# A change to a kernel

A Trainium2 kernel in Tile for eight cores. Each change is traced through the code before it is run; then its result is given, and at the end why.

## The inputs

From the reference program:

~~~python
kernel_name = 'mk_flamingo_gated_d1_seqx_r8_03339c'
~~~

The reference program's inputs, by name, type and shape, before any split over the cores:

~~~text
x: bfloat16 [4, 256, 128]
ctx_768: bfloat16 [4, 512, 96]
g_xattn: bfloat16 [1]
g_ffn: bfloat16 [1]
L0_xattn_Wq: bfloat16 [128, 128]
L0_xattn_bq: bfloat16 [128]
L0_xattn_Wk: bfloat16 [96, 128]
L0_xattn_bk: bfloat16 [128]
L0_xattn_Wv: bfloat16 [96, 128]
L0_xattn_bv: bfloat16 [128]
L0_ffn_norm1_w: bfloat16 [128]
L0_ffn_norm2_w: bfloat16 [128]
L0_ffn_wq: bfloat16 [128, 128]
L0_ffn_wk: bfloat16 [128, 128]
L0_ffn_wv: bfloat16 [128, 128]
L0_ffn_wo: bfloat16 [128, 128]
L0_ffn_router_w: bfloat16 [128, 8]
L0_ffn_sh_gate: bfloat16 [128, 256]
L0_ffn_sh_up: bfloat16 [128, 256]
L0_ffn_sh_down: bfloat16 [256, 128]
L0_ffn_e_gate: bfloat16 [8, 128, 256]
L0_ffn_e_up: bfloat16 [8, 128, 256]
L0_ffn_e_down: bfloat16 [8, 256, 128]
~~~

## The kernel

This version passes the check below. Parts that the changes do not touch are left out, as marked.

~~~python
import concourse.bass as bass
from concourse import mybir
from concourse.masks import make_identity
BF = mybir.dt.bfloat16
F32 = mybir.dt.float32
ALU = mybir.AluOpType
ACTF = mybir.ActivationFunctionType
AX = mybir.AxisListType
ENG = mybir.EngineType
LNEXP = "natural_log_exp_and_others"
SILU = "silu_and_others"
Z_LO, Z_HI = 1e-24, 1e30
NEED = 18 * 1024
EPS_HI, EPS_LO = 0.01129150390625, 2.2172927856445312e-05
def input_shard_spec():
    pair = ("core_a", "core_b")
    return {"x": (pair, None, None), "ctx_768": (pair, None, None)}
def kernel(tc, ins, outs):
    nc = tc.nc
    out = outs[0]
    x, ctx = ins["x"], ins["ctx_768"]
    W = {k[3:]: v for k, v in ins.items() if k.startswith("L0_")}
    with tc.sbuf_pool(name="sb", bufs=1) as sb, tc.psum_pool(name="ps", bufs=7) as ps, tc.psum_pool(name="pd", bufs=1) as pd:
        def psum(shape, dt=F32):
            return ps.tile(shape, dt, name="pst", tag="ps")
        def T(shape, dt, name):
            return sb.tile(shape, dt, name=name)
        def load(name, shape, src, eng=nc.sync):
            t = T(shape, BF, name)
            eng.dma_start(out=t[:], in_=src)
            return t
        def col(name, w, eng=nc.gpsimd):
            return load(name, [128, 1], w.rearrange("(p o) -> p o", o=1), eng)
        def row(w):
            return w.rearrange("(o p) -> o p", o=1)
        with tc.manual_schedule(engines={ENG.Pool, ENG.SP, ENG.DVE, ENG.Activation}):
# ... lines 37 to 84 left out
            nc.vector.memset(cn[:], 0.0)
            onec = T([128, 1], BF, "onec")
            nc.vector.memset(onec[:], 1.0)
        half = nc.partition_id() % 2
        def wt(kind, e):
            if e == 0:
                return (shg[:], shu[:], shd[:])[kind]
            return (eg[:, e - 1, :], eu[:, e - 1, :], ed[:, e - 1])[kind]
        def ln_exp(name, src, bias, n, scale=1.0, TT=T):
            a = TT([128, n], F32, name + "_l")
            nc.scalar.activation(a[:], src, ACTF.Ln, bias=bias[:], scale=scale)
            r = TT([128, n], F32, name)
            e = nc.scalar.activation(r[:], a[:], ACTF.Exp, scale=-0.5)
            return r, e
        wqd = wqm[:].rearrange("p i r -> p (i r)")[:, 0:512].rearrange("p (i c) -> p i c", i=4)
        n1f = T([128, 1], F32, "n1f")
        n1q = T([128, 1], F32, "n1q")
        n2f = T([128, 1], F32, "n2f")
# ... lines 103 to 105 left out
        tgx = T([128, 1], F32, "tgx")
        tgf = T([128, 1], F32, "tgf")
        kT = T([128, 512], BF, "kT")
        qT = T([128, 256], BF, "qT")
        cT = T([96, 512], BF, "cT")
        def small_weights():
            nc.gpsimd.tensor_copy(n1f[:], n1[:])
            nc.gpsimd.tensor_scalar(n1q[:], n1[:], 8.0 ** -0.5, None, ALU.mult)
            nc.gpsimd.tensor_scalar(wks[:], wk[:], n1f[:], None, ALU.mult)
            for i in range(4):
                nc.gpsimd.tensor_scalar(wqd[:, i, :].rearrange("p (j r) -> p j r", r=32)[:, :, 8 * i:8 * i + 8],
                                        wq[:].rearrange("p (j r) -> p j r", r=32)[:, :, 8 * i:8 * i + 8], n1q[:], None, ALU.mult)
            nc.gpsimd.tensor_scalar(wvs[:], wv[:], n1f[:], None, ALU.mult)
        dm = pd.tile([128, 512], F32, name="dm")
        def warm(n, w=1):
            while n > 0:
                k = min(n, w)
                nc.tensor.matmul(dm[:, 0:128 * k], wz[:, 0:128], wz[:, 0:128 * k], start=True, stop=True)
                n -= k
        def tanh_exp(name, g):
            a = T([128, 1], F32, name + "_e")
            nc.scalar.activation(a[:], g[:], ACTF.Exp, scale=2.0)
            return a
        def tanh_col(name, a, dst):
            b = T([128, 1], F32, name + "_p")
            nc.vector.tensor_scalar(b[:], a[:], 1.0, None, ALU.add)
            c = T([128, 1], F32, name + "_r")
            nc.vector.reciprocal(c[:], b[:])
            nc.vector.tensor_scalar(dst[:], c[:], -2.0, 1.0, ALU.mult, ALU.add)
        def gather(res, cn):
            every = T([128, 8, 128], BF, "every")
            counts = T([128, 8, 2], BF, "counts")
            with tc.collective(replica_groups=[list(range(8))], shared_outs=[every[:], counts[:]], sems=1) as cc:
                (recv,) = cc.sems
                cc.remote_dma_broadcast_einops(counts[:], cn[:], remote_sem=recv, repeat="R p f -> S p R f")
                cc.remote_dma_broadcast_einops(every[:], res[:], remote_sem=recv, repeat="R p f -> S p R f")
                cc.wait_inc(recv, 32, acquire=[every[:], counts[:]])
            nc.sync.dma_start(out=out.rearrange("b (p t) d -> p b (t d)", t=2),
                              in_=every[:].rearrange("p (b t) f -> p b (t f)", t=2))
            return counts
        def fast():
            nc.tensor.matmul(dm[:, 0:128], wz[:, 0:128], wz[:, bass.ds(half * 128, 128)], start=True, stop=True)
            warm(12, 4)
            ctp = psum([96, 4, 128], BF)
            for c in range(4):
                nc.tensor.transpose(ctp[:, c, :], cs[:, c, :], ident[:])
            warm(2)
            st = T([128, 2, 6], F32, "st")
            mv = T([128, 2, 2], F32, "mv")
# ... lines 155 to 165 left out
            kp = [psum([128, 256]) for c in range(2)]
            def keys(c):
                nc.tensor.matmul(kp[c][:], Wk[:], cT[:, c * 256:(c + 1) * 256], start=True, stop=True)
            for c in range(2):
# ... lines 170 to 176 left out
            vp = psum([128, 4, 128])
            def values(c):
                nc.tensor.matmul(vp[:, c, :], cT[:, c * 128:(c + 1) * 128], Wv[:], start=True, stop=True)
            for t in range(2):
# ... lines 181 to 192 left out
            for c in range(2):
                nc.scalar.copy(kT[:, c * 256:(c + 1) * 256], kp[c][:])
            for c in range(4):
                values(c)
            nc.vector.tensor_scalar(qT[:, 0:128], qp[0][:], bq[:], 128.0 ** -0.5, ALU.add, ALU.mult)
            nc.vector.tensor_scalar(qT[:, 128:256], qp[1][:], bq[:], 128.0 ** -0.5, ALU.add, ALU.mult)
            nc.gpsimd.tensor_scalar(tgx[:], tg2[:], -2.0, 1.0, ALU.mult, ALU.add)
            nc.gpsimd.tensor_scalar(bvt[:], bvb[:], tgx[:], None, ALU.mult)
            small_weights()
            PT = T([128, 2, 4, 128], BF, "PT")
            ss = [psum([128, 4, 128]) for t in range(2)]
            for t in range(2):
                for c in range(4):
                    nc.tensor.matmul(ss[t][:, c, :], kT[:, c * 128:(c + 1) * 128], qT[:, t * 128:(t + 1) * 128], start=True, stop=True)
                nc.scalar.activation(PT[:, t], ss[t][:], ACTF.Exp)
            nc.vector.scalar_tensor_tensor(vx[:, :, 0:128], vp[:], tgx[:], bvt[:].rearrange("p (o d) -> p o d", o=1).to_broadcast([128, 4, 128]), ALU.mult, ALU.add)
            warm(4)
            os_ = [psum([128, 129]) for t in range(2)]
            for t in range(2):
                for c in range(4):
                    nc.tensor.matmul(os_[t][:], PT[:, t, c, :], vx[:, c, :], start=c == 0, stop=c == 3)
            warm(34, 2)
            tgfe = tanh_exp("tgf", gf)
            x2 = T([128, 2, 128], F32, "x2")
            zs = T([128, 18], F32, "zs")
            st2 = T([128, 2, 6], F32, "st2")
            mv2 = T([128, 2, 2], F32, "mv2")
            rs = [T([128, 1], F32, f"rs{t}") for t in range(2)]
            h = T([128, 2, 128], BF, "h")
            hT = T([128, 256], BF, "hT")
            r23 = [None, None]
            nc.vector.reciprocal(rs[0][:], os_[0][:, 128:129])
            nc.vector.scalar_tensor_tensor(x2[:, 0, :], os_[0][:, 0:128], rs[0][:], xs[:, 0, :], ALU.mult, ALU.add)
            nc.vector.reciprocal(rs[1][:], os_[1][:, 128:129])
            nc.vector.bn_stats(st2[:, 0, :], x2[:, 0, :])
            nc.vector.scalar_tensor_tensor(x2[:, 1, :], os_[1][:, 0:128], rs[1][:], xs[:, 1, :], ALU.mult, ALU.add)
            nc.vector.bn_aggr(mv2[:, 0, :], st2[:, 0, :])
            r23[0], _ = ln_exp("r23a", mv2[:, 0, 1:2], eps11, 1, scale=1.0 + 1e-6)
            nc.vector.bn_stats(st2[:, 1, :], x2[:, 1, :])
            nc.vector.tensor_copy(zs[:, 0:1], os_[0][:, 128:129])
            nc.vector.bn_aggr(mv2[:, 1, :], st2[:, 1, :])
            r23[1], _ = ln_exp("r23b", mv2[:, 1, 1:2], eps11, 1, scale=1.0 + 1e-6)
            htp = [psum([128, 128], BF) for t in range(2)]
            r2l = T([128, 2], F32, "r2_l")
            r2 = T([128, 2], F32, "r2")
            for t in range(2):
                nc.vector.tensor_scalar(h[:, t, :], x2[:, t, :], mv2[:, t, 0:1], r23[t][:], ALU.subtract, ALU.mult)
                nc.tensor.transpose(htp[t][:], h[:, t, :], ident[:])
                warm(5 if t == 0 else 3)
            nc.scalar.copy(hT[:, 0:128], htp[0][:])
            nc.scalar.activation(r2l[:], mv2[:, :, 1], ACTF.Ln, bias=eps5[:])
            nc.vector.tensor_copy(zs[:, 1:2], os_[1][:, 128:129])
            nc.vector.tensor_copy(hT[:, 128:256], htp[1][:])
            kps = [psum([128, 128]) for c in range(2)]
            vps = psum([128, 2, 128])
            qps = [psum([128, 2, 128]) for c in range(2)]
            kt = T([128, 256], BF, "kt")
            qt = T([128, 4, 128], BF, "qt")
            nc.tensor.matmul(kps[0][:], wks[:], hT[:, 0:128], start=True, stop=True)
            nc.tensor.matmul(vps[:, 0, :], hT[:, 0:128], wvs[:], start=True, stop=True)
            warm(1)
            nc.scalar.copy(kt[:, 0:128], kps[0][:])
            nc.scalar.activation(r2[:], r2l[:], ACTF.Exp, scale=-0.5)
            for i in range(4):
                nc.tensor.matmul(qps[i // 2][:, i % 2, :], wqd[:, i, :], hT[:, bass.ds(half * 128, 128)], start=True, stop=True)
            nc.tensor.matmul(kps[1][:], wks[:], hT[:, 128:256], start=True, stop=True)
            nc.tensor.matmul(vps[:, 1, :], hT[:, 128:256], wvs[:], start=True, stop=True)
            warm(5)
            nc.vector.tensor_copy(qt[:, 0:2, :], qps[0][:])
            nc.scalar.copy(qt[:, 2:4, :], qps[1][:])
            nc.vector.tensor_copy(kt[:, 128:256], kps[1][:])
            nc.vector.tensor_copy(vs[:, :, :, 0:8], vps[:].rearrange("p c (h d) -> p c h d", d=8))
            pt = T([128, 4, 2, 4, 128], BF, "pt")
            sc = {}
            def scores(j, c):
                s = psum([128, 4, 128])
                nc.tensor.matmul(s[:], kt[32 * j:32 * j + 32, c * 128:(c + 1) * 128], qt[32 * j:32 * j + 32], start=True, stop=True)
                sc[j, c] = s
            def exps(j, c):
                nc.scalar.activation(pt[:, j, c], sc[j, c][:], ACTF.Exp)
            cx = T([128, 16, 8], BF, "cx")
            cxT = [T([64, 128], BF, f"cxT{i}") for i in range(2)]
            def av(j):
                for i in range(4):
                    for c in range(2):
                        hd = 4 * j + i
                        nc.tensor.matmul(o[j // 2][:, hd % 8, :], pt[:, j, c, i, :], vs[:, c, hd, :], start=c == 0, stop=c == 1)
            def norm(hf, n=0):
                rz = T([128, 8, 1], F32, f"rz{hf}")
                nc.vector.reciprocal(rz[:], o[hf][:, :, 8:9])
                nc.vector.tensor_mul(cx[:, 8 * hf:8 * hf + 8, :], o[hf][:, :, 0:8], rz[:].to_broadcast([128, 8, 8]))
                cxp = psum([64, 128], BF)
                nc.tensor.transpose(cxp[:], cx[:, 8 * hf:8 * hf + 8, :].rearrange("p h d -> p (h d)"), ident[:])
                warm(n)
                nc.vector.tensor_copy(cxT[hf][:], cxp[:])
            x2o = T([128, 128], F32, "x2o")
            nc.gpsimd.tensor_copy(x2o[:], x2[:].rearrange("p t d -> p (t d)")[:, bass.ds(half * 128, 128)])
            mo = T([128, 2], F32, "mo")
            nc.gpsimd.tensor_copy(mo[:], mv2[:].rearrange("p t d -> p (t d)")[:, bass.ds(half * 2, 2)])
            ro = T([128, 1], F32, "ro")
            nc.gpsimd.tensor_copy(ro[:], r2[:, bass.ds(half, 1)])
            Xo = T([128, 128], F32, "Xo")
            nc.gpsimd.tensor_scalar(Xo[:], x2o[:], mo[:, 0:1], ro[:], ALU.subtract, ALU.mult)
            Xh = T([128, 128], BF, "Xh")
            nc.gpsimd.tensor_copy(Xh[:], Xo[:])
            Xl = T([128, 128], BF, "Xl")
            nc.gpsimd.tensor_tensor(Xl[:], Xo[:], Xh[:], ALU.subtract)
            tanh_col("tgf", tgfe, tgf)
            nc.vector.tensor_copy(n2f[:], n2[:])
            for i in (0, 2):
                s0 = psum([128, 2, 128])
                nc.tensor.matmul(s0[:], kt[0:32, 0:128], qt[0:32, i:i + 2, :], start=True, stop=True)
                nc.scalar.activation(pt[:, 0, 0, i:i + 2, :], s0[:], ACTF.Exp)
            scores(1, 0)
            scores(0, 1)
# ... lines 308 to 329 left out
            for k in range(2):
                nc.tensor.matmul(wop[:, 128:129], ones[:], epsr[:, k:k + 1], start=k == 0, stop=k == 1)
            nc.tensor.matmul(wop[:, 0:128], ident[:], Xh[:], start=True, stop=False)
            nc.tensor.matmul(wop[:, 0:128], ident[:], Xl[:], start=False, stop=False)
            warm(1)
            av(3)
            nc.tensor.matmul(wop[:, 0:128], cxT[0][:], wo[0:64, :], start=False, stop=False)
            warm(8)
            nc.vector.tensor_copy(zs[:, 2:10], o[0][:, :, 8])
            norm(1, 6)
            nc.vector.tensor_copy(zs[:, 10:18], o[1][:, :, 8])
            nc.tensor.matmul(wop[:, 0:128], cxT[1][:], wo2[:], start=False, stop=True)
            warm(15)
            X2 = wop[:, 0:128]
            sq = T([128, 129], F32, "sq")
            msq = T([128, 1], F32, "msq")
            nc.scalar.activation(sq[:], wop[:], ACTF.Square, accum_out=msq[:])
            r4l = T([128, 1], F32, "r4_l")
            r4 = T([128, 1], F32, "r4")
            nc.scalar.activation(r4l[:], msq[:], ACTF.Ln, scale=1.0 / 128)
            nc.scalar.activation(r4[:], r4l[:], ACTF.Exp, scale=-0.5)
            nc.scalar.preload_act_table_set(SILU)
            zl = T([128, 18], F32, "zl")
            nc.vector.tensor_scalar(zl[:], zs[:], Z_HI, None, ALU.is_le)
            zo = T([128, 18], F32, "zo")
            zc = T([128, 1], F32, "zc")
            nc.vector.scalar_tensor_tensor(zo[:], zs[:], Z_LO, zl[:], ALU.is_ge, ALU.mult, accum_out=zc[:])
            acc0 = T([128, 128], F32, "acc0")
            nc.vector.scalar_tensor_tensor(acc0[:], X2, tgf[:], x2o[:], ALU.mult, ALU.add)
            h2 = T([128, 128], BF, "h2")
            nc.vector.tensor_scalar(h2[:], X2, r4[:], None, ALU.mult)
            h2p = psum([128, 128], BF)
            nc.tensor.transpose(h2p[:], h2[:], ident[:])
            warm(6)
            h2T = T([128, 128], BF, "h2T")
            nc.vector.tensor_scalar(h2T[:], h2p[:], n2f[:], None, ALU.mult)
            nc.vector.tensor_copy(cn[:, 0:1], zc[:])
            lp = psum([128, 8])
            nc.tensor.matmul(lp[:], h2T[:], rw[:], start=True, stop=True)
            fin = psum([128, 128])
            def ffn_in(es, kind):
                n = len(es)
                g = psum([128, n, 2, 128])
                for k, e in enumerate(es):
                    for c in range(2):
                        nc.tensor.matmul(g[:, k, c, :], wt(kind, e)[:, c * 128:(c + 1) * 128], h2T[:], start=True, stop=True)
                return g
            def silu(es, g):
                sg = T([128, len(es), 2, 128], BF, f"sg{es[0]}")
                nc.scalar.activation(sg[:], g[:], ACTF.Silu)
                return sg
            def mul(es, sg, u):
                hd = T([128, len(es), 2, 128], BF, f"hd{es[0]}")
                nc.vector.tensor_mul(hd[:], u[:], sg[:])
                return hd
            def down(es, hd):
                yp = psum([128, len(es), 128])
                for k, e in enumerate(es):
                    for c in range(2):
                        nc.tensor.matmul(yp[:, k, :], hd[:, k, c, :], wt(2, e)[:, c, :], start=c == 0, stop=c == 1)
                return yp
            def scale(es, yp):
                ty = T([128, len(es), 128], BF, f"ty{es[0]}")
                for k, e in enumerate(es):
                    nc.scalar.activation(ty[:, k, :], yp[:, k, :], ACTF.Copy, scale=comb[:, e - 1:e])
                return ty
            def add(es, ty, first=False, last=False):
                for k in range(len(es)):
                    nc.tensor.matmul(fin[:], ident[:], ty[:, k, :], start=first and k == 0, stop=last and k == len(es) - 1)
            A, B, C, D, S = (1, 2), (3, 4), (5, 6), (7, 8), (0,)
            gS = ffn_in(S, 0)
            gA = ffn_in(A, 0)
            uA = ffn_in(A, 1)
            uS = ffn_in(S, 1)
            gB = ffn_in(B, 0)
            top = T([128, 8], F32, "top")
            nc.vector.max(top[:], lp[:])
            hm = T([128, 1], F32, "hm")
            nc.vector.tensor_scalar(hm[:], top[:, 0:1], -0.5, None, ALU.mult)
            sS = silu(S, gS)
            th = T([128, 8], F32, "th")
            nc.scalar.activation(th[:], top[:], ACTF.Tanh, bias=hm[:], scale=0.5)
            sA = silu(A, gA)
            uSs = T([128, 1, 2, 128], BF, "uSs")
            nc.scalar.copy(uSs[:], uS[:])
            sB = silu(B, gB)
            m1 = T([128, 8], F32, "m1")
            nc.vector.tensor_scalar(m1[:], lp[:], top[:, 0:1], None, ALU.is_ge)
            mk = T([128, 8], F32, "mk")
            nc.vector.tensor_scalar(mk[:], lp[:], top[:, 1:2], 0.5, ALU.is_ge, ALU.mult)
            sgn = T([128, 8], F32, "sgn")
            nc.gpsimd.tensor_sub(sgn[:], m1[:], mk[:])
            hS = T([128, 1, 2, 128], BF, "hd0")
            nc.gpsimd.tensor_mul(hS[:], uSs[:], sS[:])
            den = T([128, 8], F32, "den")
            nc.vector.tensor_scalar(den[:], th[:], -1.0, 1.0, ALU.mult, ALU.add)
            rden = T([128, 8], F32, "rden")
            nc.vector.reciprocal(rden[:], den[:])
            ex = T([128, 8], F32, "ex")
            Z = T([128, 1], F32, "Z")
            nc.vector.scalar_tensor_tensor(ex[:], th[:], 1.0, rden[:], ALU.add, ALU.mult, accum_out=Z[:])
            gC = ffn_in(C, 0)
            sC = silu(C, gC)
            uB = ffn_in(B, 1)
            gD = ffn_in(D, 0)
            hA = mul(A, sA, uA)
            dh = T([128, 1], F32, "dh")
            nc.vector.tensor_scalar(dh[:], ex[:, 1:2], -0.5, 0.5, ALU.mult, ALU.add)
            rZ = T([128, 1], F32, "rZ")
            nc.vector.reciprocal(rZ[:], Z[:])
            tw = T([128, 1], F32, "tw")
            nc.scalar.activation(tw[:], dh[:], ACTF.Tanh, scale=rZ[:])
            sD = silu(D, gD)
            yA = down(A, hA)
            uC = ffn_in(C, 1)
            hB = mul(B, sB, uB)
            comb = T([128, 8], F32, "comb")
            nc.vector.scalar_tensor_tensor(comb[:], sgn[:], tw[:], mk[:], ALU.mult, ALU.add)
            cg = T([128, 2], F32, "cg")
            nc.gpsimd.tensor_scalar(cg[:], comb[:, 6:8], tgf[:], None, ALU.mult)
            for c in range(2):
                nc.tensor.matmul(fin[:], hS[:, 0, c, :], shd[:, c, :], start=c == 0, stop=False)
            uD = ffn_in(D, 1)
            hC = mul(C, sC, uC)
            tA = scale(A, yA)
            yB = down(B, hB)
            tB = scale(B, yB)
            hD = T([128, 2, 2, 128], BF, "hd7")
            nc.vector.tensor_mul(hD[:, 0], uD[:, 0], sD[:, 0])
            add(A, tA)
            yC = down(C, hC)
            nc.vector.tensor_mul(hD[:, 1], uD[:, 1], sD[:, 1])
            y7 = psum([128, 128])
            for c in range(2):
                nc.tensor.matmul(y7[:], hD[:, 0, c, :], wt(2, 7)[:, c, :], start=c == 0, stop=c == 1)
            add(B, tB)
            tC = scale(C, yC)
            y8 = psum([128, 128])
            for c in range(2):
                nc.tensor.matmul(y8[:], hD[:, 1, c, :], wt(2, 8)[:, c, :], start=c == 0, stop=c == 1)
            add(C, tC, last=True)
            f7 = T([128, 128], F32, "f7")
            nc.vector.scalar_tensor_tensor(f7[:], y7[:], cg[:, 0:1], acc0[:], ALU.mult, ALU.add)
            f8 = T([128, 128], F32, "f8")
            nc.vector.scalar_tensor_tensor(f8[:], y8[:], cg[:, 1:2], f7[:], ALU.mult, ALU.add)
            nc.vector.scalar_tensor_tensor(res[:], fin[:], tgf[:], f8[:], ALU.mult, ALU.add)
        def slow():
            def T(shape, dt, name):
                return sb.tile(shape, dt, name="g_" + name)
            PT = T([128, 4, 256], BF, "PT")
            for t in range(2):
# ... lines 481 to 484 left out
                P = T([128, 512], BF, f"P{t}")
# ... lines 486 to 506 left out
            for t in range(2):
                nc.vector.tensor_scalar(h[:, t, :], x2[:, t, :], mv2[:, t, 0:1], r23[:, t:t + 1], ALU.subtract, ALU.mult)
                htp = psum([128, 128], BF)
                nc.tensor.transpose(htp[:], h[:, t, :], ident[:])
                nc.vector.tensor_copy(hT[:, t * 128:(t + 1) * 128], htp[:])
            kps = psum([128, 256])
            nc.tensor.matmul(kps[:], wks[:], hT[:], start=True, stop=True)
            qps = psum([128, 4, 128])
            for i in range(4):
                nc.tensor.matmul(qps[:, i, :], wqd[:, i, :], hT[:, bass.ds(half * 128, 128)], start=True, stop=True)
            vps = psum([128, 2, 128])
            for c in range(2):
                nc.tensor.matmul(vps[:, c, :], hT[:, c * 128:(c + 1) * 128], wvs[:], start=True, stop=True)
            kt = T([128, 256], BF, "kt")
            nc.scalar.copy(kt[:], kps[:])
            qt = T([128, 512], BF, "qt")
            nc.vector.tensor_copy(qt[:], qps[:].rearrange("p i q -> p (i q)"))
            nc.vector.tensor_copy(vs[:, :, :, 0:8], vps[:].rearrange("p c (h d) -> p c h d", d=8))
            x2o = T([128, 128], F32, "x2o")
            nc.gpsimd.tensor_copy(x2o[:], x2[:].rearrange("p t d -> p (t d)")[:, bass.ds(half * 128, 128)])
            mo = T([128, 2], F32, "mo")
            nc.gpsimd.tensor_copy(mo[:], mv2[:].rearrange("p t d -> p (t d)")[:, bass.ds(half * 2, 2)])
            ro = T([128, 1], F32, "ro")
            nc.gpsimd.tensor_copy(ro[:], r2[:, bass.ds(half, 1)])
            Xo = T([128, 128], F32, "Xo")
            nc.gpsimd.tensor_scalar(Xo[:], x2o[:], mo[:, 0:1], ro[:], ALU.subtract, ALU.mult)
            cx = T([128, 16, 8], BF, "cx")
            cxT = [T([64, 128], BF, f"cxT{i}") for i in range(2)]
            for hf in range(2):
                o = psum([128, 8, 9])
                for hd in range(8 * hf, 8 * hf + 8):
                    j, i = hd // 4, hd % 4
                    s = psum([128, 256])
                    nc.tensor.matmul(s[:], qt[32 * j:32 * j + 32, i * 128:(i + 1) * 128], kt[32 * j:32 * j + 32, :], start=True, stop=True)
                    nm = sb.tile([128, 1], F32, name="g_nmh", bufs=2)
                    nc.vector.tensor_reduce(nm[:], s[:], AX.X, ALU.max, negate=True)
                    P = sb.tile([128, 256], BF, name="g_Ph", bufs=2)
# ... lines 544 to 547 left out
                    pt = sb.tile([128, 2, 128], BF, name="g_pt", bufs=2)
# ... lines 549 to 587 left out
            Z = T([128, 1], F32, "Z")
# ... lines 589 to 600 left out
            acc = sb.tile([128, 128], F32, name="g_acc", bufs=2)
            nc.vector.tensor_copy(acc[:], X2[:])
            for e in range(9):
# ... lines 604 to 608 left out
                sg = sb.tile([128, 2, 128], BF, name="g_sg", bufs=2)
                nc.scalar.activation(sg[:], gp[:], ACTF.Silu)
                hd = sb.tile([128, 2, 128], BF, name="g_hd", bufs=2)
# ... lines 612 to 615 left out
                nxt = sb.tile([128, 128], F32, name="g_acc", bufs=2)
# ... lines 617 to 634 left out
~~~

## The check

Each version is built for the chip and then run in the instruction-level simulator with its race detector on. The run must end, and the outputs must be finite and agree with the reference within bounds. A version can fail by a data race, a semaphore race, a deadlock, NaN or inf, wrong values, a read of memory that it has not written, or a refusal by the build. The simulator fills memory that was never written with NaN and refuses most reads of bytes that still belong to an earlier tile. Tile gives a tile its slot at its first write; tiles of one tag take their slots in the order in which the code first writes them, while other ready work may be reordered; a deadlock over slots is found when the kernel is built. The race detector takes semaphore waits and drains, with what follows from them, as order. Queue order serves between TensorE's matmuls and transposes, except in the row-tile case below; on another engine it does not order a compute instruction's write after an earlier compute instruction's read, whatever the distance. It also counts as data races, when nothing orders them, two engines on one PSUM bank and 32-partition quadrant, reads included; two matmuls from different row tiles of one tiling mode into one bank and quadrant; and two Pool instructions in which different Q7 cores both read or both write the same 16 partitions, the cores being counted from each operand's start partition. A wait on an engine's compute instruction covers its earlier compute instructions. Most reads of SBUF or PSUM bytes last written under another tensor's name are refused, padding included.

## Change 1, to the kernel above

~~~diff
--- before.py
+++ after.py
@@ -85,7 +85,7 @@
             nc.vector.memset(cn[:], 0.0)
             onec = T([128, 1], BF, "onec")
             nc.vector.memset(onec[:], 1.0)
-        half = nc.partition_id() % 2
+        ix = {}
         def wt(kind, e):
             if e == 0:
                 return (shg[:], shu[:], shd[:])[kind]
@@ -108,6 +108,12 @@
         kT = T([128, 512], BF, "kT")
         qT = T([128, 256], BF, "qT")
         cT = T([96, 512], BF, "cT")
+        rwf = T([128, 8], F32, "rwf")
+        rwh = T([128, 8], BF, "rwh")
+        rwl = T([128, 8], BF, "rwl")
+        woT = T([128, 128], BF, "woT")
+        wrh = T([64, 2, 8], BF, "wrh")
+        wrl = T([64, 2, 8], BF, "wrl")
         def small_weights():
             nc.gpsimd.tensor_copy(n1f[:], n1[:])
             nc.gpsimd.tensor_scalar(n1q[:], n1[:], 8.0 ** -0.5, None, ALU.mult)
@@ -116,6 +122,10 @@
                 nc.gpsimd.tensor_scalar(wqd[:, i, :].rearrange("p (j r) -> p j r", r=32)[:, :, 8 * i:8 * i + 8],
                                         wq[:].rearrange("p (j r) -> p j r", r=32)[:, :, 8 * i:8 * i + 8], n1q[:], None, ALU.mult)
             nc.gpsimd.tensor_scalar(wvs[:], wv[:], n1f[:], None, ALU.mult)
+            nc.gpsimd.tensor_copy(n2f[:], n2[:])
+            nc.gpsimd.tensor_scalar(rwf[:], rw[:], n2f[:], None, ALU.mult)
+            nc.gpsimd.tensor_copy(rwh[:], rwf[:])
+            nc.gpsimd.tensor_sub(rwl[:], rwf[:], rwh[:])
         dm = pd.tile([128, 512], F32, name="dm")
         def warm(n, w=1):
             while n > 0:
@@ -144,7 +154,8 @@
                               in_=every[:].rearrange("p (b t) f -> p b (t f)", t=2))
             return counts
         def fast():
-            nc.tensor.matmul(dm[:, 0:128], wz[:, 0:128], wz[:, bass.ds(half * 128, 128)], start=True, stop=True)
+            ix["pe"] = nc.tensor.partition_id() % 2
+            nc.tensor.matmul(dm[:, 0:128], wz[:, 0:128], wz[:, bass.ds(ix["pe"] * 128, 128)], start=True, stop=True)
             warm(12, 4)
             ctp = psum([96, 4, 128], BF)
             for c in range(4):
@@ -199,6 +210,7 @@
             nc.gpsimd.tensor_scalar(tgx[:], tg2[:], -2.0, 1.0, ALU.mult, ALU.add)
             nc.gpsimd.tensor_scalar(bvt[:], bvb[:], tgx[:], None, ALU.mult)
             small_weights()
+            ix["pool"] = nc.gpsimd.partition_id() % 2
             PT = T([128, 2, 4, 128], BF, "PT")
             ss = [psum([128, 4, 128]) for t in range(2)]
             for t in range(2):
@@ -211,8 +223,12 @@
             for t in range(2):
                 for c in range(4):
                     nc.tensor.matmul(os_[t][:], PT[:, t, c, :], vx[:, c, :], start=c == 0, stop=c == 3)
-            warm(34, 2)
+            warm(24, 2)
+            wtp = psum([128, 128], BF)
+            nc.tensor.transpose(wtp[:], wo[:], ident[:])
+            warm(10, 2)
             tgfe = tanh_exp("tgf", gf)
+            nc.scalar.copy(woT[:], wtp[:])
             x2 = T([128, 2, 128], F32, "x2")
             zs = T([128, 18], F32, "zs")
             st2 = T([128, 2, 6], F32, "st2")
@@ -220,23 +236,27 @@
             rs = [T([128, 1], F32, f"rs{t}") for t in range(2)]
             h = T([128, 2, 128], BF, "h")
             hT = T([128, 256], BF, "hT")
-            r23 = [None, None]
+            r23l = T([128, 2], F32, "r23l")
+            r23 = T([128, 2], F32, "r23")
+            def rms1(t):
+                nc.scalar.activation(r23l[:, t:t + 1], mv2[:, t, 1:2], ACTF.Ln, bias=eps11[:], scale=1.0 + 1e-6)
+                nc.scalar.activation(r23[:, t:t + 1], r23l[:, t:t + 1], ACTF.Exp, scale=-0.5)
             nc.vector.reciprocal(rs[0][:], os_[0][:, 128:129])
             nc.vector.scalar_tensor_tensor(x2[:, 0, :], os_[0][:, 0:128], rs[0][:], xs[:, 0, :], ALU.mult, ALU.add)
             nc.vector.reciprocal(rs[1][:], os_[1][:, 128:129])
             nc.vector.bn_stats(st2[:, 0, :], x2[:, 0, :])
             nc.vector.scalar_tensor_tensor(x2[:, 1, :], os_[1][:, 0:128], rs[1][:], xs[:, 1, :], ALU.mult, ALU.add)
             nc.vector.bn_aggr(mv2[:, 0, :], st2[:, 0, :])
-            r23[0], _ = ln_exp("r23a", mv2[:, 0, 1:2], eps11, 1, scale=1.0 + 1e-6)
+            rms1(0)
             nc.vector.bn_stats(st2[:, 1, :], x2[:, 1, :])
             nc.vector.tensor_copy(zs[:, 0:1], os_[0][:, 128:129])
             nc.vector.bn_aggr(mv2[:, 1, :], st2[:, 1, :])
-            r23[1], _ = ln_exp("r23b", mv2[:, 1, 1:2], eps11, 1, scale=1.0 + 1e-6)
+            rms1(1)
             htp = [psum([128, 128], BF) for t in range(2)]
             r2l = T([128, 2], F32, "r2_l")
             r2 = T([128, 2], F32, "r2")
             for t in range(2):
-                nc.vector.tensor_scalar(h[:, t, :], x2[:, t, :], mv2[:, t, 0:1], r23[t][:], ALU.subtract, ALU.mult)
+                nc.vector.tensor_scalar(h[:, t, :], x2[:, t, :], mv2[:, t, 0:1], r23[:, t:t + 1], ALU.subtract, ALU.mult)
                 nc.tensor.transpose(htp[t][:], h[:, t, :], ident[:])
                 warm(5 if t == 0 else 3)
             nc.scalar.copy(hT[:, 0:128], htp[0][:])
@@ -254,13 +274,19 @@
             nc.scalar.copy(kt[:, 0:128], kps[0][:])
             nc.scalar.activation(r2[:], r2l[:], ACTF.Exp, scale=-0.5)
             for i in range(4):
-                nc.tensor.matmul(qps[i // 2][:, i % 2, :], wqd[:, i, :], hT[:, bass.ds(half * 128, 128)], start=True, stop=True)
+                nc.tensor.matmul(qps[i // 2][:, i % 2, :], wqd[:, i, :], hT[:, bass.ds(ix["pe"] * 128, 128)], start=True, stop=True)
             nc.tensor.matmul(kps[1][:], wks[:], hT[:, 128:256], start=True, stop=True)
             nc.tensor.matmul(vps[:, 1, :], hT[:, 128:256], wvs[:], start=True, stop=True)
             warm(5)
             nc.vector.tensor_copy(qt[:, 0:2, :], qps[0][:])
             nc.scalar.copy(qt[:, 2:4, :], qps[1][:])
             nc.vector.tensor_copy(kt[:, 128:256], kps[1][:])
+            aux = psum([128, 3, 8])
+            for k, r in enumerate((rwh, rwl)):
+                nc.tensor.matmul(aux[:, 2, :], hT[:, bass.ds(ix["pe"] * 128, 128)], r[:], start=k == 0, stop=k == 1)
+            for c in range(2):
+                for k, r in enumerate((rwh, rwl)):
+                    nc.tensor.matmul(aux[0:64, c, :], woT[:, 64 * c:64 * c + 64], r[:], start=k == 0, stop=k == 1)
             nc.vector.tensor_copy(vs[:, :, :, 0:8], vps[:].rearrange("p c (h d) -> p c h d", d=8))
             pt = T([128, 4, 2, 4, 128], BF, "pt")
             sc = {}
@@ -286,19 +312,28 @@
                 warm(n)
                 nc.vector.tensor_copy(cxT[hf][:], cxp[:])
             x2o = T([128, 128], F32, "x2o")
-            nc.gpsimd.tensor_copy(x2o[:], x2[:].rearrange("p t d -> p (t d)")[:, bass.ds(half * 128, 128)])
+            nc.gpsimd.tensor_copy(x2o[:], x2[:].rearrange("p t d -> p (t d)")[:, bass.ds(ix["pool"] * 128, 128)])
             mo = T([128, 2], F32, "mo")
-            nc.gpsimd.tensor_copy(mo[:], mv2[:].rearrange("p t d -> p (t d)")[:, bass.ds(half * 2, 2)])
+            nc.gpsimd.tensor_copy(mo[:], mv2[:].rearrange("p t d -> p (t d)")[:, bass.ds(ix["pool"] * 2, 2)])
             ro = T([128, 1], F32, "ro")
-            nc.gpsimd.tensor_copy(ro[:], r2[:, bass.ds(half, 1)])
+            nc.gpsimd.tensor_copy(ro[:], r2[:, bass.ds(ix["pool"], 1)])
             Xo = T([128, 128], F32, "Xo")
             nc.gpsimd.tensor_scalar(Xo[:], x2o[:], mo[:, 0:1], ro[:], ALU.subtract, ALU.mult)
             Xh = T([128, 128], BF, "Xh")
             nc.gpsimd.tensor_copy(Xh[:], Xo[:])
             Xl = T([128, 128], BF, "Xl")
             nc.gpsimd.tensor_tensor(Xl[:], Xo[:], Xh[:], ALU.subtract)
+            nc.vector.tensor_copy(wrh[:], aux[0:64, 0:2, :])
+            nc.vector.tensor_sub(wrl[:], aux[0:64, 0:2, :], wrh[:])
+            lx = T([128, 8], F32, "lx")
+            nc.vector.tensor_copy(lx[:], aux[:, 2, :])
             tanh_col("tgf", tgfe, tgf)
-            nc.vector.tensor_copy(n2f[:], n2[:])
+            ri = T([128, 2], F32, "ri")
+            nc.vector.reciprocal(ri[:], r23[:])
+            rio = T([128, 1], F32, "rio")
+            nc.gpsimd.tensor_copy(rio[:], ri[:, bass.ds(ix["pool"], 1)])
+            lxs = T([128, 8], F32, "lxs")
+            nc.gpsimd.tensor_scalar(lxs[:], lx[:], ro[:], rio[:], ALU.mult, ALU.mult)
             for i in (0, 2):
                 s0 = psum([128, 2, 128])
                 nc.tensor.matmul(s0[:], kt[0:32, 0:128], qt[0:32, i:i + 2, :], start=True, stop=True)
@@ -334,11 +369,16 @@
             warm(1)
             av(3)
             nc.tensor.matmul(wop[:, 0:128], cxT[0][:], wo[0:64, :], start=False, stop=False)
+            lp = psum([128, 8])
+            nc.tensor.matmul(lp[:], cxT[0][:], wrh[:, 0, :], start=True, stop=False)
+            nc.tensor.matmul(lp[:], cxT[0][:], wrl[:, 0, :], start=False, stop=False)
             warm(8)
             nc.vector.tensor_copy(zs[:, 2:10], o[0][:, :, 8])
             norm(1, 6)
             nc.vector.tensor_copy(zs[:, 10:18], o[1][:, :, 8])
             nc.tensor.matmul(wop[:, 0:128], cxT[1][:], wo2[:], start=False, stop=True)
+            nc.tensor.matmul(lp[:], cxT[1][:], wrh[:, 1, :], start=False, stop=False)
+            nc.tensor.matmul(lp[:], cxT[1][:], wrl[:, 1, :], start=False, stop=True)
             warm(15)
             X2 = wop[:, 0:128]
             sq = T([128, 129], F32, "sq")
@@ -348,130 +388,116 @@
             r4 = T([128, 1], F32, "r4")
             nc.scalar.activation(r4l[:], msq[:], ACTF.Ln, scale=1.0 / 128)
             nc.scalar.activation(r4[:], r4l[:], ACTF.Exp, scale=-0.5)
-            nc.scalar.preload_act_table_set(SILU)
             zl = T([128, 18], F32, "zl")
             nc.vector.tensor_scalar(zl[:], zs[:], Z_HI, None, ALU.is_le)
             zo = T([128, 18], F32, "zo")
             zc = T([128, 1], F32, "zc")
             nc.vector.scalar_tensor_tensor(zo[:], zs[:], Z_LO, zl[:], ALU.is_ge, ALU.mult, accum_out=zc[:])
-            acc0 = T([128, 128], F32, "acc0")
-            nc.vector.scalar_tensor_tensor(acc0[:], X2, tgf[:], x2o[:], ALU.mult, ALU.add)
+            lt = T([128, 8], F32, "lt")
+            nc.vector.tensor_add(lt[:], lp[:], lxs[:])
+            top = T([128, 8], F32, "top")
+            nc.vector.max(top[:], lt[:])
+            dl = T([128, 8], F32, "dl")
+            nc.vector.tensor_scalar(dl[:], top[:], top[:, 0:1], None, ALU.subtract)
+            ex = T([128, 8], F32, "ex")
+            Z = T([128, 1], F32, "Z")
+            nc.scalar.activation(ex[:], dl[:], ACTF.Exp, scale=r4[:], accum_out=Z[:])
+            nc.scalar.preload_act_table_set(SILU)
+            m1 = T([128, 8], F32, "m1")
+            nc.vector.tensor_scalar(m1[:], lt[:], top[:, 0:1], None, ALU.is_ge)
+            mk = T([128, 8], F32, "mk")
+            nc.vector.tensor_scalar(mk[:], lt[:], top[:, 1:2], 0.5, ALU.is_ge, ALU.mult)
+            sgn = T([128, 8], F32, "sgn")
+            nc.gpsimd.tensor_sub(sgn[:], m1[:], mk[:])
             h2 = T([128, 128], BF, "h2")
             nc.vector.tensor_scalar(h2[:], X2, r4[:], None, ALU.mult)
             h2p = psum([128, 128], BF)
             nc.tensor.transpose(h2p[:], h2[:], ident[:])
             warm(6)
+            dh = T([128, 1], F32, "dh")
+            nc.vector.tensor_scalar(dh[:], ex[:, 1:2], -0.5, 0.5, ALU.mult, ALU.add)
+            rZ = T([128, 1], F32, "rZ")
+            nc.vector.reciprocal(rZ[:], Z[:])
             h2T = T([128, 128], BF, "h2T")
             nc.vector.tensor_scalar(h2T[:], h2p[:], n2f[:], None, ALU.mult)
             nc.vector.tensor_copy(cn[:, 0:1], zc[:])
-            lp = psum([128, 8])
-            nc.tensor.matmul(lp[:], h2T[:], rw[:], start=True, stop=True)
-            fin = psum([128, 128])
-            def ffn_in(es, kind):
-                n = len(es)
-                g = psum([128, n, 2, 128])
+            acc0 = T([128, 128], F32, "acc0")
+            nc.vector.scalar_tensor_tensor(acc0[:], X2, tgf[:], x2o[:], ALU.mult, ALU.add)
+            def ffn_in(es, kind, g=None):
+                g = psum([128, len(es), 2, 128]) if g is None else g
                 for k, e in enumerate(es):
                     for c in range(2):
                         nc.tensor.matmul(g[:, k, c, :], wt(kind, e)[:, c * 128:(c + 1) * 128], h2T[:], start=True, stop=True)
                 return g
-            def silu(es, g):
-                sg = T([128, len(es), 2, 128], BF, f"sg{es[0]}")
-                nc.scalar.activation(sg[:], g[:], ACTF.Silu)
-                return sg
-            def mul(es, sg, u):
-                hd = T([128, len(es), 2, 128], BF, f"hd{es[0]}")
-                nc.vector.tensor_mul(hd[:], u[:], sg[:])
-                return hd
-            def down(es, hd):
-                yp = psum([128, len(es), 128])
+            sg = T([128, 9, 2, 128], BF, "sg")
+            hd = T([128, 9, 2, 128], BF, "hd")
+            def silu(e, n, g):
+                nc.scalar.activation(sg[:, e:e + n], g, ACTF.Silu)
+            def mul(e, n, u):
+                nc.vector.tensor_mul(hd[:, e:e + n], u, sg[:, e:e + n])
+            def down(es, yp=None, first=True, last=True):
+                yp = psum([128, len(es), 128]) if yp is None else yp
                 for k, e in enumerate(es):
                     for c in range(2):
-                        nc.tensor.matmul(yp[:, k, :], hd[:, k, c, :], wt(2, e)[:, c, :], start=c == 0, stop=c == 1)
+                        nc.tensor.matmul(yp[:, k, :], hd[:, e, c, :], wt(2, e)[:, c, :], start=first and c == 0, stop=last and c == 1)
                 return yp
-            def scale(es, yp):
-                ty = T([128, len(es), 128], BF, f"ty{es[0]}")
-                for k, e in enumerate(es):
-                    nc.scalar.activation(ty[:, k, :], yp[:, k, :], ACTF.Copy, scale=comb[:, e - 1:e])
-                return ty
-            def add(es, ty, first=False, last=False):
-                for k in range(len(es)):
-                    nc.tensor.matmul(fin[:], ident[:], ty[:, k, :], start=first and k == 0, stop=last and k == len(es) - 1)
-            A, B, C, D, S = (1, 2), (3, 4), (5, 6), (7, 8), (0,)
-            gS = ffn_in(S, 0)
+            ty = T([128, 8, 128], BF, "ty")
+            def scale(e, y):
+                nc.scalar.activation(ty[:, e, :], y, ACTF.Copy, scale=comb[:, e - 1:e])
+            def add(e, last=False):
+                nc.tensor.matmul(fin[:], ident[:], ty[:, e, :], start=False, stop=last)
+            A, B, C, D = (1, 2), (3, 4), (5, 6), (7, 8)
             gA = ffn_in(A, 0)
             uA = ffn_in(A, 1)
-            uS = ffn_in(S, 1)
             gB = ffn_in(B, 0)
-            top = T([128, 8], F32, "top")
-            nc.vector.max(top[:], lp[:])
-            hm = T([128, 1], F32, "hm")
-            nc.vector.tensor_scalar(hm[:], top[:, 0:1], -0.5, None, ALU.mult)
-            sS = silu(S, gS)
-            th = T([128, 8], F32, "th")
-            nc.scalar.activation(th[:], top[:], ACTF.Tanh, bias=hm[:], scale=0.5)
-            sA = silu(A, gA)
-            uSs = T([128, 1, 2, 128], BF, "uSs")
-            nc.scalar.copy(uSs[:], uS[:])
-            sB = silu(B, gB)
-            m1 = T([128, 8], F32, "m1")
-            nc.vector.tensor_scalar(m1[:], lp[:], top[:, 0:1], None, ALU.is_ge)
-            mk = T([128, 8], F32, "mk")
-            nc.vector.tensor_scalar(mk[:], lp[:], top[:, 1:2], 0.5, ALU.is_ge, ALU.mult)
-            sgn = T([128, 8], F32, "sgn")
-            nc.gpsimd.tensor_sub(sgn[:], m1[:], mk[:])
-            hS = T([128, 1, 2, 128], BF, "hd0")
-            nc.gpsimd.tensor_mul(hS[:], uSs[:], sS[:])
-            den = T([128, 8], F32, "den")
-            nc.vector.tensor_scalar(den[:], th[:], -1.0, 1.0, ALU.mult, ALU.add)
-            rden = T([128, 8], F32, "rden")
-            nc.vector.reciprocal(rden[:], den[:])
-            ex = T([128, 8], F32, "ex")
-            Z = T([128, 1], F32, "Z")
-            nc.vector.scalar_tensor_tensor(ex[:], th[:], 1.0, rden[:], ALU.add, ALU.mult, accum_out=Z[:])
+            uB = ffn_in(B, 1)
             gC = ffn_in(C, 0)
-            sC = silu(C, gC)
-            uB = ffn_in(B, 1)
+            S = psum([128, 2, 2, 128])
+            ffn_in((0,), 0, S[:, 0:1])
+            ffn_in((0,), 1, S[:, 1:2])
+            uC = ffn_in(C, 1)
             gD = ffn_in(D, 0)
-            hA = mul(A, sA, uA)
-            dh = T([128, 1], F32, "dh")
-            nc.vector.tensor_scalar(dh[:], ex[:, 1:2], -0.5, 0.5, ALU.mult, ALU.add)
-            rZ = T([128, 1], F32, "rZ")
-            nc.vector.reciprocal(rZ[:], Z[:])
+            uD = ffn_in(D, 1)
+            silu(1, 1, gA[:, 0:1])
+            silu(2, 1, gA[:, 1:2])
+            silu(3, 2, gB[:])
             tw = T([128, 1], F32, "tw")
             nc.scalar.activation(tw[:], dh[:], ACTF.Tanh, scale=rZ[:])
-            sD = silu(D, gD)
-            yA = down(A, hA)
-            uC = ffn_in(C, 1)
-            hB = mul(B, sB, uB)
+            silu(5, 2, gC[:])
+            silu(0, 1, S[:, 0:1])
+            silu(7, 2, gD[:])
+            mul(1, 1, uA[:, 0:1])
+            mul(2, 1, uA[:, 1:2])
+            mul(3, 2, uB[:])
             comb = T([128, 8], F32, "comb")
             nc.vector.scalar_tensor_tensor(comb[:], sgn[:], tw[:], mk[:], ALU.mult, ALU.add)
-            cg = T([128, 2], F32, "cg")
-            nc.gpsimd.tensor_scalar(cg[:], comb[:, 6:8], tgf[:], None, ALU.mult)
-            for c in range(2):
-                nc.tensor.matmul(fin[:], hS[:, 0, c, :], shd[:, c, :], start=c == 0, stop=False)
-            uD = ffn_in(D, 1)
-            hC = mul(C, sC, uC)
-            tA = scale(A, yA)
-            yB = down(B, hB)
-            tB = scale(B, yB)
-            hD = T([128, 2, 2, 128], BF, "hd7")
-            nc.vector.tensor_mul(hD[:, 0], uD[:, 0], sD[:, 0])
-            add(A, tA)
-            yC = down(C, hC)
-            nc.vector.tensor_mul(hD[:, 1], uD[:, 1], sD[:, 1])
-            y7 = psum([128, 128])
-            for c in range(2):
-                nc.tensor.matmul(y7[:], hD[:, 0, c, :], wt(2, 7)[:, c, :], start=c == 0, stop=c == 1)
-            add(B, tB)
-            tC = scale(C, yC)
-            y8 = psum([128, 128])
-            for c in range(2):
-                nc.tensor.matmul(y8[:], hD[:, 1, c, :], wt(2, 8)[:, c, :], start=c == 0, stop=c == 1)
-            add(C, tC, last=True)
-            f7 = T([128, 128], F32, "f7")
-            nc.vector.scalar_tensor_tensor(f7[:], y7[:], cg[:, 0:1], acc0[:], ALU.mult, ALU.add)
+            cg = T([128, 1], F32, "cg")
+            nc.gpsimd.tensor_scalar(cg[:], comb[:, 7:8], tgf[:], None, ALU.mult)
+            mul(5, 2, uC[:])
+            mul(0, 1, S[:, 1:2])
+            mul(7, 1, uD[:, 0:1])
+            mul(8, 1, uD[:, 1:2])
+            yA = down(A)
+            yB = down(B)
+            yC = down(C)
+            scale(1, yA[:, 0, :])
+            scale(2, yA[:, 1, :])
+            scale(3, yB[:, 0, :])
+            scale(4, yB[:, 1, :])
+            scale(5, yC[:, 0, :])
+            fin = psum([128, 128])
+            down((0,), fin[:].rearrange("p (o d) -> p o d", o=1), last=False)
+            add(1)
+            add(2)
+            y7 = down((7,))
+            y8 = down((8,))
+            nc.vector.tensor_scalar(ty[:, 6, :], yC[:, 1, :], comb[:, 5:6], None, ALU.mult)
+            nc.vector.tensor_scalar(ty[:, 7, :], y7[:, 0, :], comb[:, 6:7], None, ALU.mult)
+            for e in range(3, 7):
+                add(e)
+            add(7, last=True)
             f8 = T([128, 128], F32, "f8")
-            nc.vector.scalar_tensor_tensor(f8[:], y8[:], cg[:, 1:2], f7[:], ALU.mult, ALU.add)
+            nc.vector.scalar_tensor_tensor(f8[:], y8[:, 0, :], cg[:], acc0[:], ALU.mult, ALU.add)
             nc.vector.scalar_tensor_tensor(res[:], fin[:], tgf[:], f8[:], ALU.mult, ALU.add)
         def slow():
             def T(shape, dt, name):
@@ -513,7 +539,7 @@
             nc.tensor.matmul(kps[:], wks[:], hT[:], start=True, stop=True)
             qps = psum([128, 4, 128])
             for i in range(4):
-                nc.tensor.matmul(qps[:, i, :], wqd[:, i, :], hT[:, bass.ds(half * 128, 128)], start=True, stop=True)
+                nc.tensor.matmul(qps[:, i, :], wqd[:, i, :], hT[:, bass.ds(ix["pe"] * 128, 128)], start=True, stop=True)
             vps = psum([128, 2, 128])
             for c in range(2):
                 nc.tensor.matmul(vps[:, c, :], hT[:, c * 128:(c + 1) * 128], wvs[:], start=True, stop=True)
@@ -523,11 +549,11 @@
             nc.vector.tensor_copy(qt[:], qps[:].rearrange("p i q -> p (i q)"))
             nc.vector.tensor_copy(vs[:, :, :, 0:8], vps[:].rearrange("p c (h d) -> p c h d", d=8))
             x2o = T([128, 128], F32, "x2o")
-            nc.gpsimd.tensor_copy(x2o[:], x2[:].rearrange("p t d -> p (t d)")[:, bass.ds(half * 128, 128)])
+            nc.gpsimd.tensor_copy(x2o[:], x2[:].rearrange("p t d -> p (t d)")[:, bass.ds(ix["pool"] * 128, 128)])
             mo = T([128, 2], F32, "mo")
-            nc.gpsimd.tensor_copy(mo[:], mv2[:].rearrange("p t d -> p (t d)")[:, bass.ds(half * 2, 2)])
+            nc.gpsimd.tensor_copy(mo[:], mv2[:].rearrange("p t d -> p (t d)")[:, bass.ds(ix["pool"] * 2, 2)])
             ro = T([128, 1], F32, "ro")
-            nc.gpsimd.tensor_copy(ro[:], r2[:, bass.ds(half, 1)])
+            nc.gpsimd.tensor_copy(ro[:], r2[:, bass.ds(ix["pool"], 1)])
             Xo = T([128, 128], F32, "Xo")
             nc.gpsimd.tensor_scalar(Xo[:], x2o[:], mo[:, 0:1], ro[:], ALU.subtract, ALU.mult)
             cx = T([128, 16, 8], BF, "cx")
~~~

### Trace

1. The hunks in order:
- `half` becomes `ix`, filled by `nc.tensor.partition_id()` in `fast` and `nc.gpsimd.partition_id()` after `small_weights()`.
- New SBUF tiles `rwf`, `rwh`, `rwl`, `woT`, `wrh`, `wrl`; Pool writes `n2f` and the three `rw` tiles.
- `wtp` (tag ps) takes a transpose of `wo`; ACT copies it to `woT`.
- `r23` becomes one [128,2] tile written by `rms1`.
- `aux` [128,3,8] (tag ps) takes router products; DVE reads it into `wrh`, `wrl`, `lx`; then `ri`, `rio`, `lxs`.
- `lp` moves earlier and becomes a four-matmul group.
- The router now works on `lt`; `ex` comes from Exp with `scale=r4`; `preload_act_table_set(SILU)` moves behind it.
- The FFN is reordered, with shared `sg`, `hd`, `ty` and bank `S`; `fin` is written later.
- `slow` uses `ix`.

2. Are the `ix` values defined before use, on the right engine? `ix["pe"]` is set on the first line of `fast` and read only by `nc.tensor.matmul`. `ix["pool"]` is set before `x2o`, `mo`, `ro`, `rio`, all `nc.gpsimd`. `slow` uses each on its matching engine. The call order of `fast` and `slow` is in left-out lines. The dynamic slice of `hT` now also serves as stationary operand, `matmul(aux[:, 2, :], hT[:, bass.ds(...)], r[:])`. The shape is K=128, M=128, moving [128,8]. The Trainium skill states no separate rule for a register offset there, so a small doubt stays.

3. Algebra of the router. `rwf = rw*n2f`, and `rwh + rwl` restores it closely. `woT` is [d, c], so `woT[:, 64c:64c+64].T @ r` is the [64,8] block of wo·rwf. `lp` sums `cxT[0]` and `cxT[1]` against both halves, hi and lo: the attention part. The residual part is Xo·rwf. Since h = (x2-mean)·r23 and Xo = (x2-mean)·ro, Xo = h·ro/r23. `lx` is h·rwf for the core's own half, and `lxs = lx*ro*rio` with `ri = 1/r23` gives it. So `lt` equals X2·rwf without r4.

4. Does the missing r4 matter? r4 is positive, so order and top two are unchanged, and `m1`, `mk` compare `lt` against values copied from `lt`. `ex = Exp(r4*(top-top0))`, with `Z` its sum. The old form (1+th)/(1-th), th = tanh(d/2), is also exp(d). `dh`, `rZ`, `tw`, `comb` then keep their formulas. Rounding: the old path rounded `h2` and `h2T` to bf16 before `rw`; the new one rounds h once and carries hi/lo weights. No loss is visible.

5. `aux` bits. Group one writes `aux[:, 2, :]` with start then stop. The c=0 group starts on partitions 0–63, which clears bits over the bank's quadrants 0 and 1, not data; the PSUM page of the Trainium skill says so. Column group 2 is already finished, and c=0 is finished before c=1 starts. Each second matmul finds bits set by its own first. DVE reads only `aux[0:64, 0:2, :]` and `aux[:, 2, :]`, all written.

6. `lp` and `wop` are open together. They are separate ps tiles, hence separate banks. `cxT` and `wrh[:, 0, :]` both start at partition 0 with K=64, so no second row tile writes `lp`. The warm matmuls go to `dm`.

7. Slots around `aux`. Order of first writes: os0, os1, wtp, htp0, htp1, kps0, vps, qps0, qps1, kps1, aux, s0... `wtp` is freed by an ACT copy, htp by copies to `hT`, os by DVE copies to `zs`. At `aux` the live ones are at most kps0, vps, qps0, qps1, kps1, aux: six of seven. Each is released by a copy that waits on no tile after `aux`. At `lp` the known long-lived tiles are o0, o1, wop. The left-out lines 308–329 hold the score tiles, but `av(3)` has consumed their exponentials by then.

8. FFN slots. Order after h2p: gA, uA, gB, uB, gC, S, uC, gD, uD, yA, yB, yC, fin, y7, y8. The first seven fill the pool once wop, lp and h2p go; none of those releases needs an FFN tile. gD (eighth) takes gA's slot after `silu(1..2)`; uD (ninth) takes uA's after `mul(1)`, `mul(2)` or gB's after `silu(3, 2)`, whichever is free first. yA needs `mul(1)`, `mul(2)`, which free uA; gC goes after `silu(5, 2)`. The remaining muls free uB, uC, S, uD. The last six, yA, yB, yC, fin, y7, y8, fit in seven. `scale` needs `comb`, whose inputs `tw`, `sgn`, `mk` need no slot beyond lp. There is no circle.

9. Shared banks read by two engines: `S` is read by ACT (`silu(0, ...)`) and by DVE (`mul(0, ...)`); the multiply needs `sg[:, 0]`, so data orders them. `yC` is read by ACT in `scale(5, yC[:, 0, :])` and by DVE for `ty[:, 6, :]`, with no data between them. Read against read collides by the PSUM page of the Trainium skill. Is it ordered? Tile serializes any same-bank pair of two engines within one tensor, and yC is one tensor. The same covers `wop` under Square and `acc0`.

10. `fin`: `down((0,), ..., last=False)` starts the bank at c=0, then add 1, 2, 3–6, 7 accumulate, stop at 7. y7 and y8 use other banks. Experts 1–7 enter through `ty`, expert 8 through `cg = comb[:, 7:8]*tgf` in `f8`; `fin` is multiplied by `tgf` and `f8` adds `acc0`. All nine terms appear once. `ty[:, 0]` is never read.

11. Operand rules. `lt`, `wrl`, `mul`, `f8` and `res` each have one PSUM input. The new Pool operations touch SBUF only and start at partition 0, so core shares coincide. The [128,1] scalars are fp32. Space: `sg` and `hd` are 4608 bytes each, the sum of the old pieces; `ty` gains 512, `uSs` and `f7` lose 1024, and the small tiles are minor.

12. `n2f` is now written only by Pool in the printed `fast`, before `rwf` and `h2T` read it. `r23` halves are written by `rms1(0)` and `rms1(1)` before `h` and `ri`. `rw`, `n2`, `wo` loads lie in left-out lines; `rw`, `n2` and `wo[0:64, :]` were read already. The full-height read `wo[:]` rests on that unseen load.

13. Table switch: Exp for `ex` precedes the SILU preload in code; Tanh among Silus occurred already. An activation whose set is absent normally gets a load inserted before it.

14. Weighing: no printed line yields a fault. The riskiest new access is the pair of readers on `yC`, closed by the same-bank serialization; after it, the dynamic stationary slice of `hT`. The forecast is that the version passes.

Verdict before the run: it passes the check (chance of passing: 80 in 100).

### Result

The version passed the check.

## Why change 1 passed

A near version read memory that it had not written, or went out of bounds:

~~~text
concourse.bass_interp.WorkerFailure: Worker process crashed during simulation: 1 (exit code 1), 2 (exit code 1), 3 (exit code 1), 4 (exit code 1), 5 (exit code 1), 6 (exit code 1), 7 (exit code 1), 8 (exit code 1)
Worker 1 raised RuntimeError: Attempt to read data for sbuf tensor rwh_194 (id: 54) accessed memory that's uninitialized
(The other workers' errors are in this exception's `raised`, and on stderr.)
~~~

From that version to this one:

~~~diff
--- before.py
+++ after.py
@@ -124,4 +124,7 @@
             nc.gpsimd.tensor_scalar(wvs[:], wv[:], n1f[:], None, ALU.mult)
             nc.gpsimd.tensor_copy(n2f[:], n2[:])
+            nc.gpsimd.tensor_scalar(rwf[:], rw[:], n2f[:], None, ALU.mult)
+            nc.gpsimd.tensor_copy(rwh[:], rwf[:])
+            nc.gpsimd.tensor_sub(rwl[:], rwf[:], rwh[:])
         dm = pd.tile([128, 512], F32, name="dm")
         def warm(n, w=1):
@@ -313,7 +316,4 @@
             mo = T([128, 2], F32, "mo")
             nc.gpsimd.tensor_copy(mo[:], mv2[:].rearrange("p t d -> p (t d)")[:, bass.ds(ix["pool"] * 2, 2)])
-            nc.gpsimd.tensor_scalar(rwf[:], rw[:], n2f[:], None, ALU.mult)
-            nc.gpsimd.tensor_copy(rwh[:], rwf[:])
-            nc.gpsimd.tensor_sub(rwl[:], rwf[:], rwh[:])
             ro = T([128, 1], F32, "ro")
             nc.gpsimd.tensor_copy(ro[:], r2[:, bass.ds(ix["pool"], 1)])
~~~

The change most easily breaks where PE starts reading the new router weights. `nc.tensor.matmul(aux[:, 2, :], hT[:, bass.ds(ix["pe"] * 128, 128)], r[:], ...)` takes `rwh` and then `rwl`, and the `woT` products read them again. All of this stands well before the block that begins `nc.gpsimd.tensor_copy(x2o[:], ...)`.

In the version that passed, `small_weights()` runs earlier in `fast`, ahead of `PT`. It ends with `nc.gpsimd.tensor_copy(rwh[:], rwf[:])` and `nc.gpsimd.tensor_sub(rwl[:], rwf[:], rwh[:])`, so each later matmul is traced as a read after that write and is made to wait for Pool.

The near version had only the `n2f` copy there. It wrote `rwf`, `rwh` and `rwl` after `mo`, below the `aux` matmuls. Dependencies come from the access history in code order, so the matmul had no earlier write to wait for. The message names this: "rwh_194 (id: 54) accessed memory that's uninitialized". It names the tensor but not the reader; the first reader in the code is the `aux[:, 2, :]` matmul, so that is the likely one.

The deciding rule, that of the writes to its tile a read waits only for those traced before it, comes from how Tile tracks dependencies; the message confirms it.

On a chip. No chip run of this version is shown, and a pass in the simulator leaves that open.

The trace in hindsight. No step named the deciding order. Step 1 places the `rw` tiles with Pool and step 3 uses `rwh` as a value, but step 12, which lists writers before readers, covers `n2f` and `r23` and omits `rwh` and `rwl` before `aux`. The trace thus passed without closing the place where the near version broke.

Step 8 is false in "need no slot beyond lp": `tw` depends on `ex`, which uses `r4`, which comes from `wop` through `msq`, so wop's slot counts too. No cycle follows, since `wop` is written before every FFN tile.

The pass settles, for the simulator, step 2's doubt over the dynamic stationary slice. Steps 7 and 12 rested partly on left-out lines (the score tiles; the loads of `rw`, `n2`, `wo`).

To carry over. When a change adds precomputed weights on one engine and matmuls that read them, check that every write stands above the first reader in the code, because a read traced before its write has nothing to wait for.
